# A change to a kernel

A Trainium2 kernel in raw Bass. Each change is traced through the code before it is run; then its result is given, and at the end why.

## The inputs

From the reference program:

~~~python
kernel_name = 'mk_gnn_resnorm_d1_gnn_r8_c74cbb'
_drawn_inputs = setup_inputs
def setup_inputs(seed: int=0):
    np.random.seed(seed)
    _w = jnp.asarray
    def _rec_inputs():
        import jax
        import jax.numpy as jnp
        _gk = jax.random.key(seed)
        x = -0.0003713 + 1 * jax.random.normal(jax.random.fold_in(_gk, 1), (6250, 256), jnp.float32)
        src = jax.random.randint(jax.random.fold_in(_gk, 2), (100000,), 0, 6250, jnp.int32)
        dst = jnp.minimum((6250 * jax.random.uniform(jax.random.fold_in(_gk, 3), (100000,)) ** 2.0).astype(jnp.int32), 49999)
        _o = jnp.argsort(dst, stable=True)
        src = src[_o]
        dst = dst[_o]
        edge_attr_64 = 0.000189758 + 1.00013 * jax.random.normal(jax.random.fold_in(_gk, 12), (100000, 64), jnp.float32)
        return (x, src, dst, edge_attr_64)
    x, src, dst, edge_attr_64 = _rec_inputs()
    def _L0_gnn_setup():
        import jax, jax.numpy as jnp
        import numpy as np
        N_NODES = 6250
        N_EDGES = 100000
        NODE_IN = 256
        EDGE_OUT = 64
        GLOBAL_IN = 128
        NODE_OUT = 256
        HIDDEN = 512
        N_GRAPHS = 64
        key = jax.random.key(seed)
        ks = jax.random.split(key, 8)
        x = jax.random.normal(ks[0], (N_NODES, NODE_IN), dtype=jnp.float32)
        edge_index = jax.random.randint(ks[1], (2, N_EDGES), 0, N_NODES, dtype=jnp.int64)
        edge_attr = jax.random.normal(ks[2], (N_EDGES, EDGE_OUT), dtype=jnp.float32)
        u = jax.random.normal(ks[3], (N_GRAPHS, GLOBAL_IN), dtype=jnp.float32)
        batch = jnp.sort(jax.random.randint(ks[4], (N_NODES,), 0, N_GRAPHS, dtype=jnp.int64))
        in_dim = NODE_IN + EDGE_OUT + GLOBAL_IN
        b1s = 1.0 / np.sqrt(in_dim)
        b2s = 1.0 / np.sqrt(HIDDEN)
        W1 = jax.random.uniform(ks[5], (in_dim, HIDDEN), dtype=jnp.float32, minval=-b1s, maxval=b1s)
        b1 = jnp.zeros((HIDDEN,), dtype=jnp.float32)
        W2 = jax.random.uniform(ks[6], (HIDDEN, NODE_OUT), dtype=jnp.float32, minval=-b2s, maxval=b2s)
        b2 = jnp.zeros((NODE_OUT,), dtype=jnp.float32)
        return {'x': x, 'edge_index': edge_index, 'edge_attr': edge_attr, 'u': u, 'batch': batch, 'W1': W1, 'b1': b1, 'W2': W2, 'b2': b2}
    _L0_gnn_all = _L0_gnn_setup()
    _L0_gnn_in = {k: v for k, v in _L0_gnn_all.items() if k in ('u', 'W1', 'b1', 'W2', 'b2')}
    del _L0_gnn_all
    return {'x': x, 'src': src, 'dst': dst, 'edge_attr_64': edge_attr_64, 'L0_gnn_u': _L0_gnn_in['u'], 'L0_gnn_W1': _L0_gnn_in['W1'], 'L0_gnn_b1': _L0_gnn_in['b1'], 'L0_gnn_W2': _L0_gnn_in['W2'], 'L0_gnn_b2': _L0_gnn_in['b2']}
def setup_inputs(seed=0):
    import zlib
    import numpy as np
    out = dict(_drawn_inputs(seed))
    spreads = {'L0_gnn_b1': (0.0, 0.1), 'L0_gnn_b2': (0.0, 0.1)}
    factors = {}
    for name, (base, spread) in spreads.items():
        noise = np.random.default_rng([zlib.crc32(name.encode()), seed]).standard_normal(out[name].shape)
        drawn = base * np.exp(spread * noise) if base else spread * noise
        out[name] = jnp.asarray(drawn.astype(out[name].dtype))
    for name, factor in factors.items():
        out[name] = (out[name] * factor).astype(out[name].dtype)
    return out
~~~

## The kernel

This version passes the check below. Parts that the changes do not touch are left out, as marked.

~~~python
from contextlib import ExitStack
import concourse.bass as bass
from concourse import mybir
F32 = mybir.dt.float32
BF16 = mybir.dt.bfloat16
I16 = mybir.dt.int16
I32 = mybir.dt.int32
U32 = mybir.dt.uint32
ALU = mybir.AluOpType
ACT = mybir.ActivationFunctionType
AX = mybir.AxisListType
P = 128
NODES, DIM = 6250, 256
EDGES, FEAT = 100000, 64
HID = 512
EPS = 1e-5
ROW = FEAT + 1
TILES = 5
UNITS = 4
FULL_COLS = EDGES // P
PART_ROWS = EDGES - FULL_COLS * P
PASS_TURNS = 17
TURNS = 2 * PASS_TURNS
GROUPS = [(0, 3), (3, 2)]
DIRECT = sum(count for _, count in GROUPS)
DIRECT_AT = [(0,), (1, 2), (3,), (4,)]
DIRECT_COLS = PASS_TURNS * DIRECT
POOL_COLS = FULL_COLS - DIRECT_COLS
N_END = TURNS * UNITS
END_COLS = POOL_COLS - N_END * TILES
END_UNITS = [TILES, TILES, TILES, END_COLS + 1 - 3 * TILES]
assert 0 < END_UNITS[3] <= TILES and len(END_UNITS) == UNITS and PART_ROWS > 0
ALL_UNITS = N_END + len(END_UNITS)
END_TILES = sum(END_UNITS[2:])
SRC_COLS = FULL_COLS + 1
FINAL_ORDER = [*range(END_UNITS[3], TILES), *range(END_UNITS[3])]
EARLY = 3
LATE_PIECES = [(0, 3), (3, 2)]
LATE_FROM = UNITS - 1
FIRST_TABLES = [[(s * TILES + j) % EARLY if s < LATE_FROM else j for j in range(TILES)] for s in range(UNITS)]
ZERO_DMAS = [int(j < EARLY) for j in range(TILES)]
BEFORE = [ZERO_DMAS[j] + sum(tiles.count(j) for tiles in FIRST_TABLES) - UNITS for j in range(TILES)]
SUM_TABLE = TILES - 1
HALVES = [(0, 13), (13, 12), (25, 13), (38, 12)]
OH_COLS = 13
BANK_COLS = 512 // ROW
DUP = 256.0
NP = 125
COLS = NODES // NP
TABLE_ROWS = P * COLS
XPART = 112
KX = DIM // P
KH = HID // P
PASS_COLS = COLS // 2
DENSE_TURNS = COLS // 2
PLAIN_TURNS = TURNS - DENSE_TURNS
X_PIECES = 8
X_PIECE = COLS * DIM // X_PIECES
assert X_PIECES <= PLAIN_TURNS
CHUNKS = 5
CC = COLS // CHUNKS
CHUNK_STEPS = CC // 2
STEPS = COLS // 2
PAIR = 2 * CHUNK_STEPS
PAIRS = STEPS // PAIR
CHUNK_ROW = CC * ROW
NW = 2 * NP
SAME_SLOTS = 2
SUM_SLOTS = 1
OUT_SLOTS = 4
def build(nc, x, src, attr, u, w1, b1, w2, b2, out):
    tables = [nc.dram_tensor(f"table{j}", [TABLE_ROWS, ROW], F32, kind="Internal").ap()
# ... lines 73 to 76 left out
    out_v = out.rearrange("(p c) d -> p (c d)", p=NP)
    table_v = [t.rearrange("(p c) r -> p (c r)", p=P) for t in tables]
    ctx = ExitStack()
    with ctx:
        def sb(name, shape, dt=F32):
            return ctx.enter_context(nc.sbuf_tensor(name, shape, dt))
        def pb(name, shape, dt=F32):
            return ctx.enter_context(nc.psum_tensor(name, shape, dt))
        def sem(name):
            return ctx.enter_context(nc.semaphore(name))
        ident = sb("ident", [P, P])
        same_weight = sb("same_weight", [P, P])
        spare_row = sb("spare_row", [P, 1])
        spare_i = sb("spare_i", [P, 1], I32)
        w1x = sb("w1x", [P, KX, HID])
        w1e = sb("w1e", [FEAT, HID])
        w2s = sb("w2s", [P, KH, DIM])
        b2_all = sb("b2_all", [P, DIM])
        b1_col = sb("b1_col", [P, KH])
        u_col = sb("u_col", [P, 1])
        hid_bias = sb("hid_bias", [P, KH])
        xs = sb("xs", [P, COLS * DIM])
        pre = sb("pre", [P, COLS * HID // P * NP])
        xt = sb("xt", [P, KX, NP])
        partial = sb("partial", [P, TILES * CHUNK_ROW])
        rcount = sb("rcount", [P, CC])
        stats = sb("stats", [P, 2, 2, 6])
        mv = sb("mv", [P, 2, 2, 2])
        std = sb("std", [P, 2, 2])
        rstd = sb("rstd", [P, 2, 2])
        shift = sb("shift", [P, 2, 2])
        eps_col = sb("eps_col", [P, 1])
        srcf = sb("srcf", [P, SRC_COLS])
        src_parts = w2s[:, :, :].rearrange("p k n -> p (k n)")[:, 0:POOL_COLS + 1].bitcast(BF16).rearrange(
            "p (s c) -> p s c", s=2)
        parts_unit = [sb(f"parts_unit{s}", [P, 2, TILES], BF16) for s in range(UNITS)]
        src_unit = [sb(f"src_unit{s}", [P, TILES]) for s in range(UNITS)]
        t_dup = sb("t_dup", [P, TILES])
        idx = [sb(f"idx{s}", [P, TILES], U32) for s in range(UNITS)]
        HALF = 2 * TILES
        PART_LEN = 3 * FEAT + 2
        A_PARTS = 2 * HALF * FEAT
        A_SAME = A_PARTS + HALF * PART_LEN
        A_PAY = A_SAME + TILES * P
        A_ZERO = A_PAY + UNITS * TILES * ROW
        A_IDENT = A_ZERO + P // 2
        A_END = max(A_IDENT + P // 2, 2 * (KH * NW + 2 * DIM + NW) + CHUNK_ROW)
        area = sb("area", [P, A_END])
        attr_raw = [area[:, a * HALF * FEAT:(a + 1) * HALF * FEAT].rearrange("p (t f) -> p t f", f=FEAT) for a in range(2)]
        attr_parts = [area[:, A_PARTS + a * HALF * PART_LEN // 2:A_PARTS + (a + 1) * HALF * PART_LEN // 2]
                      .bitcast(BF16).rearrange("p (t f) -> p t f", f=PART_LEN) for a in range(2)]
        same = [area[:, A_SAME + b * TILES * P // 2:A_SAME + (b + 1) * TILES * P // 2].bitcast(BF16)
                .rearrange("p (t e) -> p t e", e=P) for b in range(2)]
        payload = [area[:, A_PAY + s * TILES * ROW:A_PAY + (s + 1) * TILES * ROW].rearrange("p (t r) -> p t r", r=ROW)
                   for s in range(UNITS)]
        zeros = area[:, A_ZERO:A_IDENT].bitcast(BF16)
        ident_b = area[:, A_IDENT:A_IDENT + P // 2].bitcast(BF16)
        at = 0
        node_area = []
        for length in (KH * NW, 2 * DIM, NW, CHUNK_ROW // 2):
            node_area.append([area[:, at + b * length:at + (b + 1) * length] for b in range(2)])
            at += 2 * length
        h_s, z, aggt, _ = node_area
        acc = [sb("acc0", [P, CHUNK_ROW])[:, :], area[:, at - CHUNK_ROW:at]]
        assert at <= A_END
        x_stage = [w2s[:, :, :].rearrange("p k n -> p (k n)")[:, KH * DIM - DIM:],
                   acc[0][:, DIRECT * FEAT:DIRECT * FEAT + DIM]]
        assert POOL_COLS + 1 <= KH * DIM - DIM and DIRECT * FEAT + DIM <= CHUNK_ROW
        src_i = pre[:, 0:SRC_COLS].bitcast(I32)
        w1u = pre[:, 1024:1024 + HID]
        raw = [acc[0][:, q * FEAT:(q + count) * FEAT].rearrange("p (t f) -> p t f", f=FEAT) for q, count in GROUPS]
        parts = [sb(f"parts{g}", [P, count, PART_LEN], BF16) for g, (_, count) in enumerate(GROUPS)]
        node_of = sb("node_of", [P, OH_COLS * P], I16)
        src_direct = sb("src_direct", [P, len(HALVES), DIRECT_COLS])
        direct_sum = partial[:, 0:PASS_COLS * ROW]
        onehot = [partial[:, at:at + cols * P // 2].bitcast(BF16)
                  for at, cols in ((PASS_COLS * ROW, HALVES[0][1]),
                                   (PASS_COLS * ROW + HALVES[0][1] * P // 2, HALVES[1][1]))]
        assert PASS_COLS * (ROW + P // 2) <= TILES * CHUNK_ROW
        ps = pb("ps", [P, 8 * 512])
        rows_p = ps[:, 0:TILES * P]
        sums_p = ps[:, 2 * 512:2 * 512 + TILES * ROW]
        bias_p = ps[:, 3 * 512:3 * 512 + KH]
# ... lines 160 to 163 left out
        h_p = [ps[:, 2 * b * 512:(2 * b + 2) * 512] for b in range(2)]
        y_p = [ps[:, (4 + b) * 512:(5 + b) * 512] for b in range(2)]
        aggt_p = [ps[0:FEAT, (6 + b) * 512:(6 + b) * 512 + NW] for b in range(2)]
# ... lines 167 to 191 left out
        s_w2 = sem("s_w2")
# ... lines 193 to 195 left out
        s_staged = sem("s_staged")
# ... lines 197 to 200 left out
        s_idx = sem("s_idx")
# ... lines 202 to 204 left out
        s_xb = sem("s_xb")
        s_xt_p = sem("s_xt_p")
# ... lines 207 to 209 left out
        s_own = sem("s_own")
        s_own_dve = sem("s_own_dve")
        s_own_pe = sem("s_own_pe")
        s_part0 = [sem(f"s_part0_{j}") for j in range(TILES)]
        s_acc0 = sem("s_acc0")
        s_part = sem("s_part")
        s_acc = sem("s_acc")
        s_rc = sem("s_rc")
        s_agg = sem("s_agg")
        s_aggt_p = sem("s_aggt_p")
        s_aggt = sem("s_aggt")
        s_h_p = sem("s_h_p")
        s_hsum = sem("s_hsum")
        s_h = sem("s_h")
        s_y = sem("s_y")
        s_z = sem("s_z")
        s_stats = sem("s_stats")
        s_mv = sem("s_mv")
# ... lines 228 to 235 left out
        def _(sp):
# ... lines 237 to 245 left out
            def load_raw(i, g, first):
                q, count = GROUPS[g]
                sp.wait_ge(s_lo, i * 2 + (g + 1))
                sp.dma_start(raw[g].rearrange("p t f -> p (t f)"),
                             attr_main[:, bass.ds(first * FEAT + (POOL_COLS + q) * FEAT, count * FEAT)]
                             ).then_inc(s_raw[g], 16)
# ... lines 252 to 271 left out
            load_attr(3, 1)
            sp.dma_start(w1x[:, :, :], w1[0:DIM, :].rearrange("(k p) n -> p k n", p=P)).then_inc(s_w, 16)
            sp.dma_start(w1u, w1[DIM + FEAT:DIM + FEAT + P, :]).then_inc(s_w, 16)
            with nc.allow_non_contiguous_dma(reason="a vector down the partitions"):
                sp.dma_start(u_col[:, :], u[0, :].rearrange("(p o) -> p o", o=1)).then_inc(s_w, 16)
                sp.dma_start(b1_col[:, :], b1.rearrange("(k p) -> p k", p=P)).then_inc(s_w, 16)
            sp.dma_start(b2_all[:, :], b2.partition_broadcast(P)).then_inc(s_w, 16)
            sp.dma_start(w1e[:, :], w1[DIM:DIM + FEAT, :]).then_inc(s_w2, 16)
            def turn(i, first):
                if first is not None:
                    load_raw(i + 1, 0, first)
                sp.wait_ge(s_attr_lo, i * 2 + 1)
                load_attr(i * 2 + 2, 0)
                if first is not None:
                    load_raw(i + 1, 1, first)
                    sp.wait_ge(s_attr_lo, i * 2 + 2)
                    load_attr(i * 2 + 3, 1)
# ... lines 289 to 304 left out
            tail = attr_raw[1].rearrange("p t f -> p (t f)")
            sp.dma_start(tail[:, 0:full], attr_main[:, at:at + full]).then_inc(s_tail, 16)
            sp.dma_start(tail[0:PART_ROWS, full:full + FEAT], attr[FULL_COLS * P:EDGES, :]).then_inc(s_tail, 16)
            sp.wait_ge(s_staged, 2 * ALL_UNITS)
            sp.wait_ge(s_xt_p, COLS + 2)
            sp.wait_ge(s_xb, COLS + 2)
            sp.dma_start(w2s[:, :, :], w2.rearrange("(k p) n -> p k n", p=P)).then_inc(s_w2, 16)
            for j in FINAL_ORDER:
                uses = BEFORE[j] + N_END + sum(j < tiles for tiles in END_UNITS) + (2 if j == SUM_TABLE else 0)
                sp.wait_ge(s_table[j], 16 * uses)
                sp.dma_start(partial[:, j * CHUNK_ROW:(j + 1) * CHUNK_ROW],
                             table_v[j][:, 0:CHUNK_ROW]).then_inc(s_part0[j], 16)
            def store_step(g, b):
                sp.wait_ge(s_out, g * 2 + 2)
                for lo, hi in ((0, XPART), (XPART, NP)):
                    sp.dma_start(out_v[lo:hi, bass.ds(g * (2 * DIM), 2 * DIM)],
                                 z[b][lo:hi, :]).then_inc(s_store, 16)
                sp.wait_ge(s_store, g * 32 + 32)
                sp.sem_inc(s_stored, 1)
            sp.sem_inc(s_stored, 2)
            with sp.Fori(0, PAIRS) as m:
                for s in range(PAIR):
                    store_step(m * PAIR + s, s % 2)
            for g in range(PAIRS * PAIR, STEPS):
                store_step(g, g % 2)
        @block.gpsimd
        def _(pool):
            nc.gpsimd.iota(src_i[:, POOL_COLS:POOL_COLS + 1], pattern=[[0, 1]], base=NODES,
                           channel_multiplier=1)
            nc.gpsimd.iota(spare_i[:, :], pattern=[[0, 1]], base=NODES, channel_multiplier=1).then_inc(s_fill, 1)
            pool.sem_inc(s_sent, OUT_SLOTS - 1)
            nc.gpsimd.iota(node_of[:, :].rearrange("p (c n) -> p c n", n=P), pattern=[[1, OH_COLS], [COLS, P]], base=0,
                           channel_multiplier=0).then_inc(s_const, 1)
            nc.gpsimd.memset(eps_col[:, :], EPS).then_inc(s_const, 1)
            nc.gpsimd.memset(ident[:, :], 0.0).then_inc(s_const, 1)
            nc.gpsimd.memset(same_weight[:, :], 1.0).then_inc(s_const, 1)
# ... lines 341 to 356 left out
            def scatter_unit(n, s, passes, tiles=TILES):
                pool.wait_ge(s_idx, n + (1 + OUT_SLOTS))
                for j in range(tiles):
                    extra = passes if j == SUM_TABLE else 0
                    pool.wait_ge(s_table[j], n * 16 + 16 * (BEFORE[j] + extra))
                    scatter(s, j, j, j == tiles - 1)
# ... lines 363 to 376 left out
            def add_pass(h, units):
                pool.wait_ge(s_pass_out, (h + 1) * len(direct_p))
                pool.wait_ge(s_table[SUM_TABLE], 16 * (BEFORE[SUM_TABLE] + units + h))
                at = h * PASS_COLS * ROW
                pool.dma_start(table_v[SUM_TABLE][:, at:at + PASS_COLS * ROW], direct_sum,
                               accum_op=ALU.add).then_inc(s_table[SUM_TABLE], 16)
            scatter_turns(1, PASS_TURNS, 0)
            add_pass(0, PASS_TURNS * UNITS)
            scatter_turns(PASS_TURNS, 2 * PASS_TURNS, 1)
            add_pass(1, TURNS * UNITS)
            for s, tiles in enumerate(END_UNITS):
                scatter_unit(N_END + s, s, 2, tiles)
            def add_tables(k, b):
                pool.wait_ge(s_aggt_p, k * CHUNK_STEPS + CHUNK_STEPS)
                for j in range(1, TILES):
                    if j > 1:
                        pool.wait_ge(s_acc, (k - 1) * (TILES - 1) + (j - 1))
                    nc.gpsimd.tensor_tensor(acc[b], partial[:, 0:CHUNK_ROW] if j == 1 else acc[b],
                                            partial[:, j * CHUNK_ROW:(j + 1) * CHUNK_ROW],
                                            ALU.add).then_inc(s_acc, 1)
            def load_chunk(k):
                if k > 1:
                    pool.wait_ge(s_acc, (k - 1) * (TILES - 1))
                for j in range(TILES):
                    pool.dma_start(partial[:, j * CHUNK_ROW:(j + 1) * CHUNK_ROW],
                                   table_v[j][:, bass.ds(k * CHUNK_ROW, CHUNK_ROW)]).then_inc(s_part, 16)
            pool.wait_ge(s_acc0, TILES - 1)
            for k in range(1, CHUNKS):
                load_chunk(k)
                pool.wait_ge(s_part, k * (16 * TILES))
                add_tables(k, k % 2)
        @block.scalar
        def _(act):
            act.sem_inc(s_pay, SUM_SLOTS)
            act.sem_inc(s_xt, 1)
            act.wait_ge(s_srcf, 4)
            def stage(n, s, tiles=TILES):
                act.wait_ge(s_idx, n + 1)
                first = n * TILES
                nc.scalar.copy(src_unit[s][:, 0:tiles], srcf[:, bass.ds(first, tiles)]).then_inc(s_staged, 1)
                nc.scalar.copy(parts_unit[s][:, :, 0:tiles], src_parts[:, :, bass.ds(first, tiles)]).then_inc(s_staged, 1)
            def evacuate(n, s, tiles=TILES):
                act.wait_ge(s_sent, n + 1)
                act.wait_ge(s_sums, n + (1 + SAME_SLOTS))
                nc.scalar.copy(payload[s][:, 0:tiles, :], sums_p[:, 0:tiles * ROW].rearrange("p (t r) -> p t r", r=ROW)
                               ).then_inc(s_pay, 1)
# ... lines 423 to 430 left out
            def attr_high(k, a, loaded, tiles=HALF, first=False):
                if tiles == HALF:
                    act.wait_ge(s_attr[a], loaded * 16)
                else:
                    act.wait_ge(s_tail, 2 * 16)
                if not first:
                    act.wait_ge(s_sums, k * 2)
                nc.scalar.copy(attr_parts[a][:, 0:tiles, 0:FEAT], attr_raw[a][:, 0:tiles, :]).then_inc(s_attr_hi, 1)
            def attr_middle(k, a, tiles=HALF):
                act.wait_ge(s_attr_rest, k + 1)
                nc.scalar.copy(attr_parts[a][:, 0:tiles, FEAT + 2:2 * FEAT + 2],
                               attr_raw[a][:, 0:tiles, :]).then_inc(s_attr_mid, 1)
# ... lines 443 to 505 left out
                    attr_high(2 * TURNS + 1, 1, TURNS + 1, END_TILES)
                    attr_middle(2 * TURNS + 1, 1, END_TILES)
                evacuate(N_END + s, s, tiles)
            act.sem_inc(s_aggt, 2)
            def save_aggt(g, b):
                act.wait_ge(s_aggt_p, g + (1 + PAIR))
                act.wait_ge(s_h_p, g + 1)
                nc.scalar.copy(aggt[b][0:FEAT, :], aggt_p[b]).then_inc(s_aggt, 1)
            def relu(g, b):
                act.wait_ge(s_hsum, g * 2 + (2 + 4))
                nc.scalar.activation(h_s[b], h_s[b], ACT.Relu).then_inc(s_h, 1)
            def normalize(g, b):
                act.wait_ge(s_mv, g * 2 + 2)
                nc.scalar.activation(std[0:NP, b, :], mv[0:NP, b, :, 1], ACT.Sqrt,
                                     bias=eps_col[0:NP, :]).then_inc(s_std, 1)
                act.wait_ge(s_shift, g + 1)
                for c in range(2):
                    nc.scalar.activation(z[b][0:NP, c * DIM:(c + 1) * DIM], z[b][0:NP, c * DIM:(c + 1) * DIM],
                                         ACT.Identity, scale=rstd[0:NP, b, c:c + 1],
                                         bias=shift[0:NP, b, c:c + 1]).then_inc(s_out, 1)
            def step(g, b, left=STEPS):
                if left > 2:
                    save_aggt(g + 2, b)
                if left > 1:
                    relu(g + 1, 1 - b)
                normalize(g, b)
# ... lines 532 to 540 left out
        def _(pe):
# ... lines 542 to 640 left out
            for s, tiles in enumerate(END_UNITS):
                add_up(N_END + s, s, 2 * TURNS + s // 2, tiles)
                if s + 1 < len(END_UNITS):
                    spread(N_END + s + 1, s + 1, END_UNITS[s + 1])
            pe.wait_ge(s_pay, ALL_UNITS + SUM_SLOTS)
            pe.wait_ge(s_pre, COLS + 1)
            pe.wait_ge(s_pass_out, 2 * len(direct_p))
            pe.wait_ge(s_w2, 2 * 16)
            pe.sem_inc(s_h_p, 2)
            pe.sem_inc(s_y, 2)
            def transpose_means(g, b, s):
                pe.wait_ge(s_aggt, g + 1)
                pe.sem_inc(s_own_pe, 1)
                means = acc[s // CHUNK_STEPS % 2].rearrange("p (c r) -> p c r", r=ROW)
                for c in range(2):
                    last = nc.tensor.transpose(aggt_p[b][:, c * NP:(c + 1) * NP],
                                               means[0:NP, s % CHUNK_STEPS * 2 + c, 0:FEAT], ident[0:NP, 0:NP])
                last.then_inc(s_aggt_p, 1)
            def first_layer_edges(g, b):
                pe.wait_ge(s_aggt, g + 3)
                pe.wait_ge(s_hsum, g * 2 + 2)
                for k in range(KH):
                    at = k // 2 * 512 + k % 2 * NW
                    last = nc.tensor.matmul(h_p[b][:, at:at + NW], w1e[:, k * P:(k + 1) * P],
                                            aggt[b][0:FEAT, :], start=True, stop=True)
                last.then_inc(s_h_p, 1)
            def second_layer(g, b):
                pe.wait_ge(s_h, g + 1)
                pe.wait_ge(s_z, g * 2 + 2)
                for c in range(2):
                    for k in range(KH):
                        at = k * NW + c * NP
                        last = nc.tensor.matmul(y_p[b][0:NP, c * DIM:(c + 1) * DIM], h_s[b][:, at:at + NP],
                                                w2s[:, k, :], start=(k == 0), stop=(k == KH - 1))
                last.then_inc(s_y, 1)
            def step(m, s, left=STEPS):
                g = m * PAIR + s
                b = s % 2
                if left > 2:
                    ahead = s + 2
                    if ahead % CHUNK_STEPS == 0:
                        pe.wait_ge(s_agg, m * 2 + (ahead // CHUNK_STEPS + 1))
                    transpose_means(g + 2, b, ahead)
                if left > 1:
                    first_layer_edges(g + 1, 1 - b)
                second_layer(g, b)
# ... lines 687 to 696 left out
        def _(dve):
# ... lines 698 to 729 left out
            def choose_rows(n, s, tiles=TILES):
                dve.wait_ge(s_pay, n + (1 + SUM_SLOTS))
                nc.vector.tensor_scalar(t_dup[:, 0:tiles].unsqueeze(2), payload[s][:, 0:tiles, FEAT:ROW], DUP,
                                        spare_row[:, 0:1], ALU.is_ge, ALU.mult).then_inc(s_dup, 1)
                dve.wait_ge(s_dup, n + 1)
                nc.vector.tensor_tensor(idx[s][:, 0:tiles], t_dup[:, 0:tiles], src_unit[s][:, 0:tiles],
                                        ALU.max).then_inc(s_idx, 1)
# ... lines 737 to 740 left out
            def save_pre(d):
                dve.wait_ge(s_pre_p, d + 2)
                nc.vector.tensor_tensor(pre[:, bass.ds(d * (KH * NP), KH * NP)].rearrange("p (k n) -> p k n", n=NP),
                                        pre_p.rearrange("p (k n) -> p k n", n=NP),
                                        hid_bias[:, :].unsqueeze(2).to_broadcast([P, KH, NP]),
                                        ALU.add).then_inc(s_pre, 1)
            def attr_rest(k, a, tiles=HALF):
                dve.wait_ge(s_attr_hi, k + 1)
                nc.vector.tensor_tensor(attr_raw[a][:, 0:tiles, :], attr_raw[a][:, 0:tiles, :],
                                        attr_parts[a][:, 0:tiles, 0:FEAT], ALU.subtract).then_inc(s_attr_rest, 1)
            def attr_low(k, a, tiles=HALF):
                dve.wait_ge(s_attr_mid, k + 1)
                nc.vector.tensor_tensor(attr_parts[a][:, 0:tiles, 2 * FEAT + 2:PART_LEN], attr_raw[a][:, 0:tiles, :],
                                        attr_parts[a][:, 0:tiles, FEAT + 2:2 * FEAT + 2],
                                        ALU.subtract).then_inc(s_attr_lo, 1)
            def rest(i, g):
                dve.wait_ge(s_hi, i * 2 + (g + 1))
                nc.vector.tensor_tensor(raw[g], raw[g], parts[g][:, :, 0:FEAT], ALU.subtract).then_inc(s_rest, 1)
# ... lines 759 to 762 left out
            def find_nodes(i, q, first, h0):
                for h in range(2):
                    n = HALVES[h0 + h][1] * P
                    dve.wait_ge(s_used, i * (2 * DIRECT) + (2 * q + h + 2 * DIRECT - 1))
                    nc.vector.tensor_scalar(onehot[h][:, 0:n], node_of[:, 0:n],
                                            src_direct[:, h0 + h, bass.ds(first + q, 1)], None,
                                            ALU.is_equal).then_inc(s_onehot, 1)
            def turn(i, d, first, h0=0, last=False):
                n = i * UNITS
                for s in range(UNITS):
                    weigh(n + s, s)
                    find_nodes(i, DIRECT_AT[s][0], first, h0)
                    choose_rows(n + s, s)
                    k, a = i * 2 + (s // 2 + 1), 1 - s // 2
                    m, g = (i, 1) if s < 2 else (i + 1, 0)
                    (attr_low if s % 2 else attr_rest)(k, a)
# ... lines 779 to 783 left out
                        find_nodes(i, q, first, h0)
                    if d is not None and s % 2 == 1:
                        save_pre(d + s // 2)
            attr_rest(0, 0)
            rest(0, 0)
            attr_low(0, 0)
            low_part(0, 0)
# ... lines 791 to 793 left out
            dve.wait_ge(s_bias_p, 1)
            nc.vector.tensor_tensor(hid_bias[:, :], bias_p, b1_col[:, :], ALU.add).then_inc(s_bias, 1)
            dve.wait_ge(s_bias, 1)
            with dve.Fori(PLAIN_TURNS, PASS_TURNS) as i:
# ... lines 798 to 801 left out
            dve.wait_ge(s_attr_lo, 2 * TURNS)
            nc.vector.memset(attr_raw[1][:, END_TILES - 1, :], 0.0).then_inc(s_tail0, 1)
            for s, tiles in enumerate(END_UNITS):
                weigh(N_END + s, s, tiles)
# ... lines 806 to 808 left out
                choose_rows(N_END + s, s, tiles)
            dve.sem_inc(s_hsum, 4)
            dve.sem_inc(s_z, 4)
            def part(j):
                return partial[:, j * CHUNK_ROW:(j + 1) * CHUNK_ROW]
            def chunk_means(k, b):
                rows = acc[b].rearrange("p (c r) -> p c r", r=ROW)
                nc.vector.tensor_scalar(rcount[:, :].unsqueeze(2), rows[:, :, FEAT:ROW], 1.0, None,
                                        ALU.max).then_inc(s_rc, 1)
                dve.wait_ge(s_rc, k * 2 + 1)
                nc.vector.reciprocal(rcount[:, :], rcount[:, :]).then_inc(s_rc, 1)
                dve.wait_ge(s_rc, k * 2 + 2)
                nc.vector.tensor_tensor(rows[:, :, 0:FEAT], rows[:, :, 0:FEAT],
                                        rcount[:, :].unsqueeze(2).to_broadcast([P, CC, FEAT]),
                                        ALU.mult).then_inc(s_agg, 1)
            def hidden_sum(g, b):
                dve.wait_ge(s_h_p, g + 3)
                dve.wait_ge(s_y, g + 1)
                both = pre[:, bass.ds(g * (2 * KH * NP), 2 * KH * NP)].rearrange("p (c k n) -> p k c n", c=2, n=NP)
                for r in range(2):
                    nc.vector.tensor_tensor(
                        h_s[b][:, r * 2 * NW:(r + 1) * 2 * NW].rearrange("p (k c n) -> p k c n", k=2, c=2),
                        h_p[b][:, r * 512:r * 512 + 2 * NW].rearrange("p (k c n) -> p k c n", k=2, c=2),
                        both[:, 2 * r:2 * r + 2, :, :], ALU.add).then_inc(s_hsum, 1)
            def layer_norm(g, b):
                dve.wait_ge(s_y, g + 3)
                dve.wait_ge(s_stored, g + 1)
                for c in range(2):
                    nc.vector.tensor_tensor(z[b][0:NP, c * DIM:(c + 1) * DIM], y_p[b][0:NP, c * DIM:(c + 1) * DIM],
                                            xs[0:NP, bass.ds(g * (2 * DIM) + c * DIM, DIM)],
                                            ALU.add).then_inc(s_z, 1)
                dve.wait_ge(s_z, g * 2 + (2 + 4))
                for c in range(2):
                    nc.vector.bn_stats(stats[0:NP, b, c, :], z[b][0:NP, c * DIM:(c + 1) * DIM]).then_inc(s_stats, 1)
                dve.wait_ge(s_stats, g * 2 + 2)
                dve.sem_inc(s_own_dve, 1)
                for c in range(2):
                    nc.vector.bn_aggr(mv[0:NP, b, c, :], stats[0:NP, b, c, :]).then_inc(s_mv, 1)
                dve.wait_ge(s_std, g + 1)
                nc.vector.reciprocal(rstd[0:NP, b, :], std[0:NP, b, :]).then_inc(s_rstd, 1)
                dve.wait_ge(s_rstd, g + 1)
                nc.vector.scalar_tensor_tensor(shift[0:NP, b, :], mv[0:NP, b, :, 0], -1.0, rstd[0:NP, b, :],
                                               ALU.mult, ALU.mult).then_inc(s_shift, 1)
            def step(m, s, left=STEPS):
                g = m * PAIR + s
                if left > 1:
                    hidden_sum(g + 1, (s + 1) % 2)
                if s % CHUNK_STEPS == 1 and left > CHUNK_STEPS:
                    k = s // CHUNK_STEPS + 1
                    dve.wait_ge(s_acc, (m * 2 + k) * (TILES - 1))
                    chunk_means(m * 2 + k, k % 2)
                layer_norm(g, s % 2)
            a, b, *others = FINAL_ORDER
            dve.wait_ge(s_part0[a], 16)
            dve.wait_ge(s_part0[b], 16)
            nc.vector.tensor_tensor(acc[0], part(a), part(b), ALU.add).then_inc(s_acc0, 1)
            for n, j in enumerate(others):
                dve.wait_ge(s_part0[j], 16)
                dve.wait_ge(s_acc0, n + 1)
                nc.vector.tensor_tensor(acc[0], acc[0], part(j), ALU.add).then_inc(s_acc0, 1)
            dve.wait_ge(s_acc0, TILES - 1)
            chunk_means(0, 0)
            hidden_sum(0, 0)
            with dve.Fori(0, PAIRS) as m:
                for s in range(PAIR):
                    step(m, s)
            for g in range(PAIRS * PAIR, STEPS):
                step(PAIRS, g - PAIRS * PAIR, STEPS - g)
_INS = ["x", "src", "edge_attr_64", "L0_gnn_u", "L0_gnn_W1", "L0_gnn_b1", "L0_gnn_W2", "L0_gnn_b2"]
def kernel(**inputs):
# ... lines 879 to 884 left out
    for name in _INS:
        a = _np.ascontiguousarray(inputs[name])
        arrays[f"in_{name}"] = a
        args.append(nc.dram_tensor(f"in_{name}", a.shape, _mybir.dt.from_np(a.dtype), kind="ExternalInput").ap())
    out = nc.dram_tensor("out_0", (NODES, DIM), F32, kind="ExternalOutput").ap()
# ... lines 890 to 893 left out
~~~

## The check

Each version is built for the chip and then run in the instruction-level simulator with its race detector on. The run must end, and the outputs must be finite and agree with the reference within bounds. A version can fail by a data race, a semaphore race, a deadlock, NaN or inf, wrong values, a read of memory that it has not written, or a refusal by the build. The simulator fills memory that was never written with NaN and refuses most reads of bytes that still belong to an earlier tile. The race detector takes semaphore waits and drains, with what follows from them, as order. Queue order serves between TensorE's matmuls and transposes, except in the row-tile case below; on another engine it does not order a compute instruction's write after an earlier compute instruction's read, whatever the distance. It also counts as data races, when nothing orders them, two engines on one PSUM bank and 32-partition quadrant, reads included; two matmuls from different row tiles of one tiling mode into one bank and quadrant; and two Pool instructions in which different Q7 cores both read or both write the same 16 partitions, the cores being counted from each operand's start partition. A wait on an engine's compute instruction covers its earlier compute instructions. Most reads of SBUF or PSUM bytes last written under another tensor's name are refused, padding included.

## Change 1, to the kernel above

~~~diff
--- before.py
+++ after.py
@@ -2,6 +2,7 @@
 import concourse.bass as bass
 from concourse import mybir
 F32 = mybir.dt.float32
+F32R = mybir.dt.float32r
 BF16 = mybir.dt.bfloat16
 I16 = mybir.dt.int16
 I32 = mybir.dt.int32
@@ -77,27 +78,25 @@
     out_v = out.rearrange("(p c) d -> p (c d)", p=NP)
     table_v = [t.rearrange("(p c) r -> p (c r)", p=P) for t in tables]
     ctx = ExitStack()
+    edge_ctx = ExitStack()
     with ctx:
         def sb(name, shape, dt=F32):
             return ctx.enter_context(nc.sbuf_tensor(name, shape, dt))
+        def edge_sb(name, shape, dt=F32):
+            return edge_ctx.enter_context(nc.sbuf_tensor(name, shape, dt))
         def pb(name, shape, dt=F32):
             return ctx.enter_context(nc.psum_tensor(name, shape, dt))
         def sem(name):
             return ctx.enter_context(nc.semaphore(name))
         ident = sb("ident", [P, P])
-        same_weight = sb("same_weight", [P, P])
         spare_row = sb("spare_row", [P, 1])
         spare_i = sb("spare_i", [P, 1], I32)
-        w1x = sb("w1x", [P, KX, HID])
-        w1e = sb("w1e", [FEAT, HID])
-        w2s = sb("w2s", [P, KH, DIM])
         b2_all = sb("b2_all", [P, DIM])
         b1_col = sb("b1_col", [P, KH])
         u_col = sb("u_col", [P, 1])
         hid_bias = sb("hid_bias", [P, KH])
         xs = sb("xs", [P, COLS * DIM])
         pre = sb("pre", [P, COLS * HID // P * NP])
-        xt = sb("xt", [P, KX, NP])
         partial = sb("partial", [P, TILES * CHUNK_ROW])
         rcount = sb("rcount", [P, CC])
         stats = sb("stats", [P, 2, 2, 6])
@@ -106,53 +105,47 @@
         rstd = sb("rstd", [P, 2, 2])
         shift = sb("shift", [P, 2, 2])
         eps_col = sb("eps_col", [P, 1])
-        srcf = sb("srcf", [P, SRC_COLS])
-        src_parts = w2s[:, :, :].rearrange("p k n -> p (k n)")[:, 0:POOL_COLS + 1].bitcast(BF16).rearrange(
-            "p (s c) -> p s c", s=2)
-        parts_unit = [sb(f"parts_unit{s}", [P, 2, TILES], BF16) for s in range(UNITS)]
-        src_unit = [sb(f"src_unit{s}", [P, TILES]) for s in range(UNITS)]
-        t_dup = sb("t_dup", [P, TILES])
-        idx = [sb(f"idx{s}", [P, TILES], U32) for s in range(UNITS)]
+        acc = [sb("acc0", [P, CHUNK_ROW])[:, :], None]
+        same_weight = edge_sb("same_weight", [P, P])
+        w1x = edge_sb("w1x", [P, KX, HID])
+        xt = edge_sb("xt", [P, KX, NP])
+        srcf = edge_sb("srcf", [P, SRC_COLS])
+        src_parts = edge_sb("src_parts", [P, 2, POOL_COLS + 1], BF16)
+        parts_unit = [edge_sb(f"parts_unit{s}", [P, 2, TILES], BF16) for s in range(UNITS)]
+        src_unit = [edge_sb(f"src_unit{s}", [P, TILES]) for s in range(UNITS)]
+        t_dup = edge_sb("t_dup", [P, TILES])
+        zeros = edge_sb("zeros", [P, P], BF16)[:, :]
+        ident_b = edge_sb("ident_b", [P, P], BF16)[:, :]
         HALF = 2 * TILES
         PART_LEN = 3 * FEAT + 2
-        A_PARTS = 2 * HALF * FEAT
-        A_SAME = A_PARTS + HALF * PART_LEN
-        A_PAY = A_SAME + TILES * P
-        A_ZERO = A_PAY + UNITS * TILES * ROW
-        A_IDENT = A_ZERO + P // 2
-        A_END = max(A_IDENT + P // 2, 2 * (KH * NW + 2 * DIM + NW) + CHUNK_ROW)
-        area = sb("area", [P, A_END])
-        attr_raw = [area[:, a * HALF * FEAT:(a + 1) * HALF * FEAT].rearrange("p (t f) -> p t f", f=FEAT) for a in range(2)]
-        attr_parts = [area[:, A_PARTS + a * HALF * PART_LEN // 2:A_PARTS + (a + 1) * HALF * PART_LEN // 2]
-                      .bitcast(BF16).rearrange("p (t f) -> p t f", f=PART_LEN) for a in range(2)]
-        same = [area[:, A_SAME + b * TILES * P // 2:A_SAME + (b + 1) * TILES * P // 2].bitcast(BF16)
-                .rearrange("p (t e) -> p t e", e=P) for b in range(2)]
-        payload = [area[:, A_PAY + s * TILES * ROW:A_PAY + (s + 1) * TILES * ROW].rearrange("p (t r) -> p t r", r=ROW)
-                   for s in range(UNITS)]
-        zeros = area[:, A_ZERO:A_IDENT].bitcast(BF16)
-        ident_b = area[:, A_IDENT:A_IDENT + P // 2].bitcast(BF16)
-        at = 0
-        node_area = []
-        for length in (KH * NW, 2 * DIM, NW, CHUNK_ROW // 2):
-            node_area.append([area[:, at + b * length:at + (b + 1) * length] for b in range(2)])
-            at += 2 * length
-        h_s, z, aggt, _ = node_area
-        acc = [sb("acc0", [P, CHUNK_ROW])[:, :], area[:, at - CHUNK_ROW:at]]
-        assert at <= A_END
-        x_stage = [w2s[:, :, :].rearrange("p k n -> p (k n)")[:, KH * DIM - DIM:],
-                   acc[0][:, DIRECT * FEAT:DIRECT * FEAT + DIM]]
-        assert POOL_COLS + 1 <= KH * DIM - DIM and DIRECT * FEAT + DIM <= CHUNK_ROW
+        attr_raw = [edge_sb(f"attr_raw{a}", [P, HALF, FEAT])[:, :, :] for a in range(2)]
+        attr_parts = [edge_sb(f"attr_parts{a}", [P, HALF, PART_LEN], BF16) for a in range(2)]
+        same = [edge_sb(f"same{b}", [P, TILES, P], BF16) for b in range(2)]
+        raw = [acc[0][:, q * FEAT:(q + count) * FEAT].rearrange("p (t f) -> p t f", f=FEAT) for q, count in GROUPS]
+        parts = [edge_sb(f"parts{g}", [P, count, PART_LEN], BF16) for g, (_, count) in enumerate(GROUPS)]
+        node_of = edge_sb("node_of", [P, OH_COLS * P], I16)
+        src_direct = edge_sb("src_direct", [P, len(HALVES), DIRECT_COLS])
+        x_stage = [edge_sb("x_stage0", [P, DIM])[:, :], acc[0][:, DIRECT * FEAT:DIRECT * FEAT + DIM]]
+        assert DIRECT * FEAT + DIM <= CHUNK_ROW
+        payload = [edge_sb(f"payload{s}", [P, TILES, ROW]) for s in range(UNITS)]
+        idx = [edge_sb(f"idx{s}", [P, TILES], U32) for s in range(UNITS)]
+        edge_ctx.close()
         src_i = pre[:, 0:SRC_COLS].bitcast(I32)
         w1u = pre[:, 1024:1024 + HID]
-        raw = [acc[0][:, q * FEAT:(q + count) * FEAT].rearrange("p (t f) -> p t f", f=FEAT) for q, count in GROUPS]
-        parts = [sb(f"parts{g}", [P, count, PART_LEN], BF16) for g, (_, count) in enumerate(GROUPS)]
-        node_of = sb("node_of", [P, OH_COLS * P], I16)
-        src_direct = sb("src_direct", [P, len(HALVES), DIRECT_COLS])
         direct_sum = partial[:, 0:PASS_COLS * ROW]
         onehot = [partial[:, at:at + cols * P // 2].bitcast(BF16)
                   for at, cols in ((PASS_COLS * ROW, HALVES[0][1]),
                                    (PASS_COLS * ROW + HALVES[0][1] * P // 2, HALVES[1][1]))]
         assert PASS_COLS * (ROW + P // 2) <= TILES * CHUNK_ROW
+        z_both = sb("z", [P, 2 * 2 * DIM])
+        z = [z_both[:, b * 2 * DIM:(b + 1) * 2 * DIM] for b in range(2)]
+        w2_raw = z_both[:, :]
+        w1e_raw = acc[0][0:FEAT, 0:HID]
+        w2r = [sb(f"w2_{part}", [P, KH * DIM], F32R) for part in ("high", "low")]
+        w1er = [sb(f"w1e_{part}", [FEAT, HID], F32R) for part in ("high", "low")]
+        aggt = [[sb(f"aggt{b}_{part}", [FEAT, NW], F32R) for part in ("high", "low")] for b in range(2)]
+        acc[1] = sb("acc1", [P, CHUNK_ROW])[:, :]
+        h_r = [[sb(f"h{b}_{part}", [P, KH * NW], F32R) for part in ("high", "low")] for b in range(2)]
         ps = pb("ps", [P, 8 * 512])
         rows_p = ps[:, 0:TILES * P]
         sums_p = ps[:, 2 * 512:2 * 512 + TILES * ROW]
@@ -218,9 +211,14 @@
         s_agg = sem("s_agg")
         s_aggt_p = sem("s_aggt_p")
         s_aggt = sem("s_aggt")
+        s_aggt_lo = sem("s_aggt_lo")
         s_h_p = sem("s_h_p")
         s_hsum = sem("s_hsum")
         s_h = sem("s_h")
+        s_relu = sem("s_relu")
+        s_h_lo = sem("s_h_lo")
+        s_w_hi = sem("s_w_hi")
+        s_w_lo = sem("s_w_lo")
         s_y = sem("s_y")
         s_z = sem("s_z")
         s_stats = sem("s_stats")
@@ -276,7 +274,6 @@
                 sp.dma_start(u_col[:, :], u[0, :].rearrange("(p o) -> p o", o=1)).then_inc(s_w, 16)
                 sp.dma_start(b1_col[:, :], b1.rearrange("(k p) -> p k", p=P)).then_inc(s_w, 16)
             sp.dma_start(b2_all[:, :], b2.partition_broadcast(P)).then_inc(s_w, 16)
-            sp.dma_start(w1e[:, :], w1[DIM:DIM + FEAT, :]).then_inc(s_w2, 16)
             def turn(i, first):
                 if first is not None:
                     load_raw(i + 1, 0, first)
@@ -305,10 +302,10 @@
             tail = attr_raw[1].rearrange("p t f -> p (t f)")
             sp.dma_start(tail[:, 0:full], attr_main[:, at:at + full]).then_inc(s_tail, 16)
             sp.dma_start(tail[0:PART_ROWS, full:full + FEAT], attr[FULL_COLS * P:EDGES, :]).then_inc(s_tail, 16)
-            sp.wait_ge(s_staged, 2 * ALL_UNITS)
-            sp.wait_ge(s_xt_p, COLS + 2)
-            sp.wait_ge(s_xb, COLS + 2)
-            sp.dma_start(w2s[:, :, :], w2.rearrange("(k p) n -> p k n", p=P)).then_inc(s_w2, 16)
+            sp.wait_ge(s_idx, ALL_UNITS + OUT_SLOTS)
+            sp.dma_start(w1e_raw, w1[DIM:DIM + FEAT, :]).then_inc(s_w2, 16)
+            sp.dma_start(w2_raw.rearrange("p (k n) -> p k n", n=DIM), w2.rearrange("(k p) n -> p k n", p=P)
+                         ).then_inc(s_w2, 16)
             for j in FINAL_ORDER:
                 uses = BEFORE[j] + N_END + sum(j < tiles for tiles in END_UNITS) + (2 if j == SUM_TABLE else 0)
                 sp.wait_ge(s_table[j], 16 * uses)
@@ -321,11 +318,19 @@
                                  z[b][lo:hi, :]).then_inc(s_store, 16)
                 sp.wait_ge(s_store, g * 32 + 32)
                 sp.sem_inc(s_stored, 1)
+            def load_chunk(k):
+                if k == 1:
+                    sp.wait_ge(s_acc0, TILES - 1)
+                else:
+                    sp.wait_ge(s_acc, (k - 1) * (TILES - 1))
+                for j in range(TILES):
+                    sp.dma_start(partial[:, j * CHUNK_ROW:(j + 1) * CHUNK_ROW],
+                                 table_v[j][:, k * CHUNK_ROW:(k + 1) * CHUNK_ROW]).then_inc(s_part, 16)
             sp.sem_inc(s_stored, 2)
-            with sp.Fori(0, PAIRS) as m:
-                for s in range(PAIR):
-                    store_step(m * PAIR + s, s % 2)
-            for g in range(PAIRS * PAIR, STEPS):
+            load_chunk(1)
+            for g in range(STEPS):
+                if g % CHUNK_STEPS == 1 and g // CHUNK_STEPS + 2 < CHUNKS:
+                    load_chunk(g // CHUNK_STEPS + 2)
                 store_step(g, g % 2)
         @block.gpsimd
         def _(pool):
@@ -386,25 +391,32 @@
             add_pass(1, TURNS * UNITS)
             for s, tiles in enumerate(END_UNITS):
                 scatter_unit(N_END + s, s, 2, tiles)
-            def add_tables(k, b):
-                pool.wait_ge(s_aggt_p, k * CHUNK_STEPS + CHUNK_STEPS)
-                for j in range(1, TILES):
-                    if j > 1:
-                        pool.wait_ge(s_acc, (k - 1) * (TILES - 1) + (j - 1))
-                    nc.gpsimd.tensor_tensor(acc[b], partial[:, 0:CHUNK_ROW] if j == 1 else acc[b],
-                                            partial[:, j * CHUNK_ROW:(j + 1) * CHUNK_ROW],
-                                            ALU.add).then_inc(s_acc, 1)
-            def load_chunk(k):
-                if k > 1:
-                    pool.wait_ge(s_acc, (k - 1) * (TILES - 1))
-                for j in range(TILES):
-                    pool.dma_start(partial[:, j * CHUNK_ROW:(j + 1) * CHUNK_ROW],
-                                   table_v[j][:, bass.ds(k * CHUNK_ROW, CHUNK_ROW)]).then_inc(s_part, 16)
-            pool.wait_ge(s_acc0, TILES - 1)
-            for k in range(1, CHUNKS):
-                load_chunk(k)
-                pool.wait_ge(s_part, k * (16 * TILES))
-                add_tables(k, k % 2)
+            def add_table(k, j):
+                if j == 1:
+                    pool.wait_ge(s_part, k * (16 * TILES))
+                    pool.wait_ge(s_aggt_p, k * CHUNK_STEPS + CHUNK_STEPS)
+                else:
+                    pool.wait_ge(s_acc, (k - 1) * (TILES - 1) + (j - 1))
+                nc.gpsimd.tensor_tensor(acc[k % 2], partial[:, 0:CHUNK_ROW] if j == 1 else acc[k % 2],
+                                        partial[:, j * CHUNK_ROW:(j + 1) * CHUNK_ROW], ALU.add).then_inc(s_acc, 1)
+            def low_hidden(g, b):
+                for c in range(2):
+                    at, end = c * KH * NP, (c + 1) * KH * NP
+                    pool.wait_ge(s_relu, g * 2 + c + 1)
+                    nc.gpsimd.tensor_tensor(h_r[b][1][:, at:end], pre[:, g * KH * NW + at:g * KH * NW + end],
+                                            h_r[b][0][:, at:end].bitcast(F32), ALU.subtract).then_inc(s_h_lo, 1)
+            pool.sem_inc(s_h_lo, 4)
+            low_hidden(0, 0)
+            for g in range(STEPS - 1):
+                low_hidden(g + 1, (g + 1) % 2)
+                q, t = g // CHUNK_STEPS, g % CHUNK_STEPS
+                if g < 2:
+                    add_table(1, 2 * g + 1)
+                    add_table(1, 2 * g + 2)
+                elif t == 0 and q + 1 < CHUNKS:
+                    add_table(q + 1, TILES - 1)
+                elif t >= 2 and q + 2 < CHUNKS:
+                    add_table(q + 2, t - 1)
         @block.scalar
         def _(act):
             act.sem_inc(s_pay, SUM_SLOTS)
@@ -506,14 +518,20 @@
                     attr_high(2 * TURNS + 1, 1, TURNS + 1, END_TILES)
                     attr_middle(2 * TURNS + 1, 1, END_TILES)
                 evacuate(N_END + s, s, tiles)
-            act.sem_inc(s_aggt, 2)
+            act.wait_ge(s_w2, 2 * 16)
+            nc.scalar.copy(w1er[0][:, :], w1e_raw).then_inc(s_w_hi, 1)
+            nc.scalar.copy(w2r[0][:, :], w2_raw).then_inc(s_w_hi, 1)
             def save_aggt(g, b):
                 act.wait_ge(s_aggt_p, g + (1 + PAIR))
                 act.wait_ge(s_h_p, g + 1)
-                nc.scalar.copy(aggt[b][0:FEAT, :], aggt_p[b]).then_inc(s_aggt, 1)
+                nc.scalar.copy(aggt[b][0][:, :], aggt_p[b]).then_inc(s_aggt, 1)
             def relu(g, b):
                 act.wait_ge(s_hsum, g * 2 + (2 + 4))
-                nc.scalar.activation(h_s[b], h_s[b], ACT.Relu).then_inc(s_h, 1)
+                act.wait_ge(s_y, g + 1)
+                nc.scalar.activation(h_r[b][0][:, :], pre[:, bass.ds(g * (KH * NW), KH * NW)], ACT.Relu).then_inc(s_h, 1)
+                for c in range(2):
+                    column = pre[:, bass.ds(g * (KH * NW) + c * (KH * NP), KH * NP)]
+                    nc.scalar.activation(column, column, ACT.Relu).then_inc(s_relu, 1)
             def normalize(g, b):
                 act.wait_ge(s_mv, g * 2 + 2)
                 nc.scalar.activation(std[0:NP, b, :], mv[0:NP, b, :, 1], ACT.Sqrt,
@@ -645,11 +663,11 @@
             pe.wait_ge(s_pay, ALL_UNITS + SUM_SLOTS)
             pe.wait_ge(s_pre, COLS + 1)
             pe.wait_ge(s_pass_out, 2 * len(direct_p))
-            pe.wait_ge(s_w2, 2 * 16)
+            pe.wait_ge(s_w_lo, 2)
             pe.sem_inc(s_h_p, 2)
             pe.sem_inc(s_y, 2)
             def transpose_means(g, b, s):
-                pe.wait_ge(s_aggt, g + 1)
+                pe.wait_ge(s_aggt_lo, g + 1)
                 pe.sem_inc(s_own_pe, 1)
                 means = acc[s // CHUNK_STEPS % 2].rearrange("p (c r) -> p c r", r=ROW)
                 for c in range(2):
@@ -657,21 +675,28 @@
                                                means[0:NP, s % CHUNK_STEPS * 2 + c, 0:FEAT], ident[0:NP, 0:NP])
                 last.then_inc(s_aggt_p, 1)
             def first_layer_edges(g, b):
-                pe.wait_ge(s_aggt, g + 3)
+                pe.wait_ge(s_aggt_lo, g + 3)
                 pe.wait_ge(s_hsum, g * 2 + 2)
                 for k in range(KH):
                     at = k // 2 * 512 + k % 2 * NW
-                    last = nc.tensor.matmul(h_p[b][:, at:at + NW], w1e[:, k * P:(k + 1) * P],
-                                            aggt[b][0:FEAT, :], start=True, stop=True)
+                    for w_part, part in ((0, 0), (1, 0), (0, 1)):
+                        last = nc.tensor.matmul(h_p[b][:, at:at + NW], w1er[w_part][:, k * P:(k + 1) * P],
+                                                aggt[b][part][:, :], start=(w_part == part == 0), stop=(part == 1))
                 last.then_inc(s_h_p, 1)
             def second_layer(g, b):
                 pe.wait_ge(s_h, g + 1)
                 pe.wait_ge(s_z, g * 2 + 2)
                 for c in range(2):
-                    for k in range(KH):
-                        at = k * NW + c * NP
-                        last = nc.tensor.matmul(y_p[b][0:NP, c * DIM:(c + 1) * DIM], h_s[b][:, at:at + NP],
-                                                w2s[:, k, :], start=(k == 0), stop=(k == KH - 1))
+                    for part in range(2):
+                        if part == 1:
+                            pe.wait_ge(s_h_lo, g * 2 + (c + 1 + 4))
+                        for k in range(KH):
+                            at = (c * KH + k) * NP
+                            for w_part in range(2 - part):
+                                last = nc.tensor.matmul(y_p[b][0:NP, c * DIM:(c + 1) * DIM],
+                                                        h_r[b][part][:, at:at + NP],
+                                                        w2r[w_part][:, k * DIM:(k + 1) * DIM],
+                                                        start=(part == k == w_part == 0), stop=(part == 1 and k == KH - 1))
                 last.then_inc(s_y, 1)
             def step(m, s, left=STEPS):
                 g = m * PAIR + s
@@ -772,7 +797,6 @@
                 for s in range(UNITS):
                     weigh(n + s, s)
                     find_nodes(i, DIRECT_AT[s][0], first, h0)
-                    choose_rows(n + s, s)
                     k, a = i * 2 + (s // 2 + 1), 1 - s // 2
                     m, g = (i, 1) if s < 2 else (i + 1, 0)
                     (attr_low if s % 2 else attr_rest)(k, a)
@@ -784,6 +808,7 @@
                         find_nodes(i, q, first, h0)
                     if d is not None and s % 2 == 1:
                         save_pre(d + s // 2)
+                    choose_rows(n + s, s)
             attr_rest(0, 0)
             rest(0, 0)
             attr_low(0, 0)
@@ -809,6 +834,10 @@
                 choose_rows(N_END + s, s, tiles)
             dve.sem_inc(s_hsum, 4)
             dve.sem_inc(s_z, 4)
+            dve.sem_inc(s_aggt_lo, 2)
+            for n, (low, whole, high) in enumerate(((w1er[1], w1e_raw, w1er[0]), (w2r[1], w2_raw, w2r[0]))):
+                dve.wait_ge(s_w_hi, n + 1)
+                nc.vector.tensor_tensor(low[:, :], whole, high[:, :].bitcast(F32), ALU.subtract).then_inc(s_w_lo, 1)
             def part(j):
                 return partial[:, j * CHUNK_ROW:(j + 1) * CHUNK_ROW]
             def chunk_means(k, b):
@@ -823,13 +852,16 @@
                                         ALU.mult).then_inc(s_agg, 1)
             def hidden_sum(g, b):
                 dve.wait_ge(s_h_p, g + 3)
-                dve.wait_ge(s_y, g + 1)
                 both = pre[:, bass.ds(g * (2 * KH * NP), 2 * KH * NP)].rearrange("p (c k n) -> p k c n", c=2, n=NP)
                 for r in range(2):
                     nc.vector.tensor_tensor(
-                        h_s[b][:, r * 2 * NW:(r + 1) * 2 * NW].rearrange("p (k c n) -> p k c n", k=2, c=2),
+                        both[:, 2 * r:2 * r + 2, :, :],
                         h_p[b][:, r * 512:r * 512 + 2 * NW].rearrange("p (k c n) -> p k c n", k=2, c=2),
                         both[:, 2 * r:2 * r + 2, :, :], ALU.add).then_inc(s_hsum, 1)
+            def low_means(g, b):
+                dve.wait_ge(s_aggt, g + 1)
+                nc.vector.tensor_tensor(aggt[b][1][:, :], aggt_p[b], aggt[b][0][:, :].bitcast(F32),
+                                        ALU.subtract).then_inc(s_aggt_lo, 1)
             def layer_norm(g, b):
                 dve.wait_ge(s_y, g + 3)
                 dve.wait_ge(s_stored, g + 1)
@@ -853,10 +885,12 @@
                 g = m * PAIR + s
                 if left > 1:
                     hidden_sum(g + 1, (s + 1) % 2)
-                if s % CHUNK_STEPS == 1 and left > CHUNK_STEPS:
+                if s % CHUNK_STEPS == 2 and left > CHUNK_STEPS:
                     k = s // CHUNK_STEPS + 1
                     dve.wait_ge(s_acc, (m * 2 + k) * (TILES - 1))
                     chunk_means(m * 2 + k, k % 2)
+                if left > 2:
+                    low_means(g + 2, s % 2)
                 layer_norm(g, s % 2)
             a, b, *others = FINAL_ORDER
             dve.wait_ge(s_part0[a], 16)
@@ -868,6 +902,8 @@
                 nc.vector.tensor_tensor(acc[0], acc[0], part(j), ALU.add).then_inc(s_acc0, 1)
             dve.wait_ge(s_acc0, TILES - 1)
             chunk_means(0, 0)
+            low_means(0, 0)
+            low_means(1, 1)
             hidden_sum(0, 0)
             with dve.Fori(0, PAIRS) as m:
                 for s in range(PAIR):
~~~

### Trace

1. Hunks in order.
- `F32R` is defined.
- Allocation: the edge buffers become `edge_sb` tensors freed by `edge_ctx.close()`. `z`, `w2r`, `w1er`, `aggt`, `acc1`, `h_r` are allocated afterwards over the freed bytes. `w2_raw` is `z_both`; `w1e_raw` is `acc[0][0:64, 0:512]`.
- New semaphores: `s_aggt_lo`, `s_relu`, `s_h_lo`, `s_w_hi`, `s_w_lo`.
- SP: early `w1e` load removed.
- SP: waits on `s_staged`, `s_xt_p`, `s_xb` replaced by `s_idx >= ALL_UNITS + OUT_SLOTS`, then both raw weight loads.
- SP: `load_chunk` moves here; store loop unrolled.
- Pool: `add_table` one add at a time; `low_hidden` writes `h_r[b][1]`.
- ACT: `s_aggt` preset dropped; high weight copies; `relu` writes `h_r[b][0]` and `pre` in place.
- PE: waits on `s_w_lo`, `s_aggt_lo`, `s_h_lo`; three-term float32r matmuls.
- DVE: `choose_rows` moves to the end of each unit; low weights; `hidden_sum` in place in `pre`; `low_means`; `chunk_means` at `s % 5 == 2`.

2. Constants. POOL_COLS = 781 − 85 = 696, N_END = 136, END_UNITS = [5,5,5,2], ALL_UNITS = 140, STEPS = 25, CHUNK_STEPS = 5, PAIR = 10, CHUNK_ROW = 650.

3. Layout, bytes per partition from the base of the freed region, before any padding.
Edge: `same_weight` 0–512, `w1x` –4608, `xt` –5608, `srcf` –8736, `src_parts` –11524, unit tiles –11704, `zeros`/`ident_b` –12216, `attr_raw` –17336, `attr_parts` –25096, `same` –27656, `parts` –29596, `node_of` –32924, `src_direct` –34284, `x_stage0` –35308, `payload` –40508, `idx` –40588.
Node: `z` 0–4096, `w2r` –12288, `w1er` –16384, `aggt` –20384, `acc1` –22984, `h_r` –38984 (four of 4000).
Persistent: 51200 + 100000 + 13000 + 2600 + about 1800 = 168600. Peak about 209200. The old kernel held the same persistent set plus `area` 28120, `w1x` 4096, `w1e` 2048, `w2s` 4096, `xt` 1000, `srcf` 3128, `same_weight` 512, `parts` 1940, `node_of` 3328, `src_direct` 1360, small tiles 260: 218500. The new total is smaller than a total that built, so space closes.

4. Does the `w2_raw` DMA overwrite `same_weight` and `w1x` early? It waits for `s_idx >= 144`, the last `choose_rows` (139). That follows `weigh(139)` and every `save_pre` on DVE; `save_pre` waits on `s_pre_p`, so the PE reads of `w1x` are done. A wait on an engine's compute instruction covers its earlier compute instructions. `w1e_raw` overlays `raw` and `x_stage[1]`; `raw` readers on DVE precede it, and the readers in `high_part`, `middle_part`, `transpose_x`, `add_b2` are left out.

5. High and low weight copies. ACT writes `w2r[0]` (4096–8192: `w1x` tail, `xt`, `srcf`) and `w1er[0]` (`attr_raw[0]`) after `act.wait_ge(s_w2, 2 * 16)`. That wait follows the DMAs, which follow `s_idx >= 144`, which follows `s_pay` of `evacuate(139)`, which covers the earlier ACT reads in `stage`. DVE low writes wait on `s_w_hi`, the same chain. `s_w2` receives exactly two increments of 16, both needed.
Is `acc[0]` overwritten while `w1e_raw` is still read? ACT's read is covered by `s_w_hi >= 1`. DVE reads `w1e_raw` at n = 0, and later writes `tensor_tensor(acc[0], part(a), part(b))` on the same engine. Waits between: `s_w_hi >= 2`, `s_part0[a]`, `s_part0[b]`. `s_part0` comes from SP DMAs that wait on `s_table` and, earlier, `s_idx >= 144`; none of these follows `s_w_lo`. `s_w_hi = 2` comes from ACT, which did not wait on DVE's subtract. `dve.wait_ge(s_w_lo, …)` does not appear. So the write to `acc[0]` columns 0–511, partitions 0–63, is unordered after the read of `w1e_raw` by `nc.vector.tensor_tensor(low, whole, …)`. The check states that queue order on an engine other than TensorE does not order a compute instruction's write after an earlier compute instruction's read at any distance. This is a data race on every schedule.

6. `z` over `w2_raw`: DVE reads it at n = 1; `layer_norm(0)` writes `z[0]` after `s_y >= 3`, from PE after `pe.wait_ge(s_w_lo, 2)`. Ordered.

7. `h_r` against `payload`. `h1_low` spans 34984–38984 and overlays `x_stage0` and `payload[0..2]`, read by scatter DMAs. `low_hidden(1)` follows `s_relu`, `s_hsum`, `chunk_means(0)`, all five `s_part0`, which follow the full `s_table` counts. The scatters are complete.

8. Hidden layout. `pre` per step is (c k n), 1000 values. `hidden_sum` views it as k c n and adds `h_p` in place; `relu` copies it to `h_r[b][0]` in (c k n); `second_layer` reads `at = (c * KH + k) * NP`. Consistent.
Inside `relu`: the first activation reads `pre[g]` and the next two write it in place with no wait between on ACT. That is a second write after read on one queue: `column` is written while the prior instruction's read is ordered only by queue position. A second race of the same kind, met at `relu(0)`, later than step 5.
`h_r[b][0]` reuse: `act.wait_ge(s_y, g + 1)` with preset 2 means `second_layer(g-2)` done, which waited on `s_h_lo >= 2(g-2)+6`, so Pool's read is done too. `h_r[b][1]` follows through `s_relu`.

9. Means path. `s_aggt` now counts from 0; `low_means(g)` waits g + 1. `s_aggt_lo` preset 2: `transpose_means(g)` waits g + 1, i.e. `low_means(g-2)`; `first_layer_edges(g)` waits g + 3, i.e. `low_means(g)`. ACT and DVE reads of bank 6/7 are serialised by `s_aggt`. The `s_aggt_p` preset is left out; `g + 11` implies 10.

10. Pool schedule. Chunk 1 at g = 0, 1; chunk 2 at g = 2, 3, 4, 5; chunk 4 ends at g = 15. `add_table(2, 1)` at g = 2 waits `s_aggt_p >= 15`, five transposes (steps 0–4); transpose 4 is issued at PE step 2 before `second_layer(2)`, needing `low_means(2)` only. `s_part >= 160` needs SP's `load_chunk(2)` at g = 1, after `store_step(0)` and `s_acc >= 4`. DVE step 2 waits `s_acc >= 4`, given at Pool g = 1; `add_table(1,1)` needs `s_aggt_p >= 10`, the preset. Step 7 waits `s_acc >= 8`, given at Pool g = 5 after `low_hidden(6)`. No cycle appears. `s_part` chunks are separated by `s_acc`.

11. Operand legality. ACT, DVE and Pool write float32r SBUF tensors; matmuls have moving widths 250 and 256 and M = 125 or 128. The Trainium skill page "PSUM — Partial Sum Buffer" notes that float32r matmuls force the full column group, but does not say whether these shapes or engine outputs are refused. `start=True` for c = 1 clears bank bits after group c = 0 is finished, and in `h_p` each k group ends before the next starts, so sums hold.

12. Weighing. A build refusal over float32r is possible but not shown. The certain printed fault met first is step 5: DVE's write of `acc[0]` after its own read of `w1e_raw` with no wait on `s_w_lo`; step 8's `relu` race follows. The forecast is a data race.

Verdict before the run: it fails with a data race (chance of passing: 12 in 100).

### Result

The version failed with a data race.

~~~text
RaceCondition: Single-core race (core 0)
WRITE(acc0) without proper synchronization with prior op READ(acc0) which is DVE instruction #1711, but this WRITE is only synchronized with DVE instructions through #1710.
Prior Instruction I-5711 : DVE TensorTensor wait:S[s_w_hi]>=1 out=[dt.float32r@w1e_low_set:[[512, 64], [1, 512]]] in=[dt.float32@acc0_set:[[650, 64], [1, 512]], dt.float32@w1e_high_set:[[512, 64], [1, 512]]] op=AluOpType.subtract  update:S[s_w_lo]++1
Current Instruction I-5716 : DVE TensorTensor wait:S[s_part0_3]>=16 out=[dt.float32@acc0_set:[[650, 128], [1, 650]]] in=[dt.float32@partial_set+1300:[[3250, 128], [1, 650]], dt.float32@partial_set+1950:[[3250, 128], [1, 650]]] op=AluOpType.add  update:S[s_acc0]++1
~~~

## Trying a fix

Step 5 found this: I-5711, DVE #1711, is the low-weight subtract reading `w1e_raw` in `acc0`; I-5716 is the first `acc[0]` add, ordered only through #1710. A `s_w_lo` wait must separate them. Step 8's `relu` overwrite needs a wait on `s_h`.

~~~diff
--- before.py
+++ after.py
@@ -530,4 +530,5 @@
                 act.wait_ge(s_y, g + 1)
                 nc.scalar.activation(h_r[b][0][:, :], pre[:, bass.ds(g * (KH * NW), KH * NW)], ACT.Relu).then_inc(s_h, 1)
+                act.wait_ge(s_h, g + 1)
                 for c in range(2):
                     column = pre[:, bass.ds(g * (KH * NW) + c * (KH * NP), KH * NP)]
@@ -894,4 +895,5 @@
                 layer_norm(g, s % 2)
             a, b, *others = FINAL_ORDER
+            dve.wait_ge(s_w_lo, 2)
             dve.wait_ge(s_part0[a], 16)
             dve.wait_ge(s_part0[b], 16)
~~~

Both low-weight subtracts raise `s_w_lo` to 2 before the wait, so the first `acc[0]` write follows the read. `relu(g)` makes `s_h` g + 1, the count `second_layer(g)` already uses, so the in-place writes follow the full read. Neither wait can close a cycle. The remaining risk is a later fault in the node phase, such as float32r precision, a semaphore order or left-out preset, which the first race hid. Chance of passing: 77 in 100.

The patched version passed the check.

The run confirms that with both waits the version passes in the simulator; the patched version was not run on a chip. The patch cures the reported race. No run tested the `relu` wait alone. The count 2 is more than `acc[0]` needs: 1 covers the `w1e_raw` read. The wait could also stand directly before that add. The change is kept whole.

## Why change 1 failed

Outside TensorE, queue order does not order a compute instruction's write after an earlier compute instruction's read; the rule comes from the check. The passing kernel had the same add, but `w1e` was a tensor of its own there, so nothing read raw weights out of `acc0`.

Harm on a chip is not settled. The Trainium skill page "VectorE: DVE Perf Modes" measures a stale read-after-write on one engine, which is a different hazard. The `w2r[1]` subtract lies between the pair, so harm is unlikely (not run).

The trace in hindsight. Step 5 decided it. Step 3 is false in two numbers. "`area` 28120": `A_END` = max(5288, 4174) = 5288 words, 21152 bytes. "218500": the old total is 211520. The new peak of 209188 is still smaller, so the space conclusion holds. Step 11's doubt is settled: the build accepted the float32r operands. Step 8's `relu` race was not reported, but the patched version adds a wait there. Step 4 rested on left-out readers, and steps 9 and 10 on an `s_aggt_p` preset of 10, inferred from the printed wait for `g + (1 + PAIR)` because its line is left out.

To carry over. When a change makes an engine other than TensorE read bytes that the same engine overwrites later, check that a wait on the semaphore of the reader or of a later compute instruction of that engine, direct or through a chain, or a drain stands between the read and that write.
